# A change to a kernel

A Trainium2 kernel in raw Bass for eight cores. Each change is traced through the code before it is run; then its result is given, and at the end why.

## The inputs

From the reference program:

~~~python
kernel_name = 'mk_seq_postln_d2_jaxref_1024_30f440'
~~~

The reference program's inputs, by name, type and shape, before any split over the cores:

~~~text
L0_attn_x: float32 [8, 2048, 1024]
L0_attn_Wi: float32 [128, 1024]
L0_attn_bi: float32 [128]
L0_attn_Ws: float32 [128, 1024]
L0_attn_bs: float32 [128]
L0_attn_Wo: float32 [1024, 128]
L0_attn_bo: float32 [1024]
L0_attn_A: float32 [128, 128]
L0_attn_B: float32 [128, 128]
L0_attn_C: float32 [128, 128]
L0_ffn_gate_w: float32 [8, 1024]
L0_ffn_gate_b: float32 [8]
L0_ffn_w1: float32 [8, 1024, 4096]
L0_ffn_b1: float32 [8, 4096]
L0_ffn_w2: float32 [8, 4096, 1024]
L0_ffn_b2: float32 [8, 1024]
L1_attn_Wk: float32 [1024, 1024]
L1_attn_Wq: float32 [1024, 1024]
L1_attn_Wv: float32 [1024, 1024]
L1_attn_Wu: float32 [1024, 1024]
L1_attn_kln_w: float32 [64]
L1_attn_kln_b: float32 [64]
L1_attn_qln_w: float32 [64]
L1_attn_qln_b: float32 [64]
L1_ffn_W_r: float32 [1024, 1024]
L1_ffn_W_k: float32 [1024, 1024]
L1_ffn_W_v: float32 [1024, 1024]
L1_ffn_mu_r: float32 [1024]
L1_ffn_mu_k: float32 [1024]
~~~

## The kernel

This version passes the check below. Parts that the changes do not touch are left out, as marked.

~~~python
import contextlib
import numpy as np
import concourse.bass as bass
import concourse.mybir as mybir
from concourse.bass_utils import run_bass_kernel_spmd
F32 = mybir.dt.float32
BF16 = mybir.dt.bfloat16
U32 = mybir.dt.uint32
AF = mybir.ActivationFunctionType
ALU = mybir.AluOpType
AX = mybir.AxisListType
T = 2048
D = 1024
NE = 8
CAP = 640
HALF = CAP // 2
XTRA = T - CAP
ROWS = NE * T
MAIN = NE * CAP
NTILE = T // 128
EPS = 1e-5
LIM = 40.0
SEG = 64
NSEG = T // SEG
TOL = 2.0 ** -6
HELD = ("dma_start", "indirect_dma_start", "dma_start_transpose")
ENGS = ("tensor", "scalar", "vector", "sync", "gpsimd")
def build():
    nc = bass.Bass("TRN2", target_bir_lowering=False)
    def din(name, shape, dtype=F32):
        return nc.dram_tensor(name, list(shape), dtype, kind="ExternalInput").ap()
    def scratch(name, shape, dtype):
        return nc.dram_tensor(name, list(shape), dtype, kind="Internal").ap()
# ... lines 34 to 49 left out
    out_d = nc.dram_tensor("out", [T, D], F32, kind="ExternalOutput").ap()
# ... lines 51 to 61 left out
    def place(name, shape, dtype, off):
        per = int(np.prod(shape[1:])) * mybir.dt.size(dtype)
        assert off + per <= 212832, (name, off, per)
        return nc.alloc_sbuf_tensor_at(name, list(shape), dtype, offset=base + off)[:]
# ... lines 66 to 74 left out
    LG = place("LG", [128, NTILE, NE], F32, OM + 2048)
# ... lines 76 to 79 left out
    MX = place("MX", [128, NTILE], F32, OM + 3200)
# ... lines 81 to 95 left out
    OF = OH + 32768
# ... lines 97 to 108 left out
    AT = place("AT", [128, 128], BF16, OY + 6144)
    BT = place("BT", [128, 128], BF16, OY + 6400)
    CN = place("CN", [128, 128], BF16, OY + 6656)
# ... lines 112 to 152 left out
    ps = nc.psum_tensor("ps", [128, 8, 512], F32).__enter__()[:]
# ... lines 154 to 159 left out
    def E(eng, method, *args, w=(), s=None, n=1, **kw):
        need = []
        for tok in w:
            if tok is None:
                continue
            sn, v = tok
            if seen[eng].get(sn, 0) < v:
                seen[eng][sn] = v
                need.append(tok)
        if s is not None:
            s = side[0] + s
            cnt[s] = cnt.get(s, 0) + n
        into[eng].append((method, args, kw, need, s, n))
        return (s, cnt[s]) if s is not None else None
    def DV(method, *args, w=(), **kw):
        return E("vector", method, *args, w=w, s="v", **kw)
    def AC(method, *args, w=(), **kw):
        return E("scalar", method, *args, w=w, s="a", **kw)
    def GP(method, *args, w=(), **kw):
        return E("gpsimd", method, *args, w=w, s="g", **kw)
    def MM(*args, w=(), inc=False, s="p", **kw):
        in_array[0] = None
        return E("tensor", "matmul", *args, w=w, s=(s if inc else None), skip_group_check=True, **kw)
    in_array = [None]
    def hold(name, weights):
        if in_array[0] != name:
            E("tensor", "ldweights", weights)
            in_array[0] = name
    def held(out, weights, rhs, w, s):
        return E("tensor", "held_", out, weights, rhs, w=w, s=s)
    def DMA(eng, sem, out, in_, w=(), **kw):
        return E(eng, "dma_start", out=out, in_=in_, w=w, s=sem, n=16, **kw)
    def V(s):
        return (side[0] + s, cnt.get(side[0] + s, 0))
    @contextlib.contextmanager
    def only_if(flag_ap, tok, name):
        before = tuple((k, v) for k, v in cnt.items() if k[0] != "~")
        kept = {e: dict(seen[e]) for e in ENGS}
        for e in ENGS:
            inner = []
            E(e, "if_", flag_ap, inner, w=(tok,))
            kept[e][tok[0]] = max(kept[e].get(tok[0], 0), tok[1])
            into[e] = inner
        side[0] = "~" + name + "_"
        for e in ENGS:
            E(e, "wait_", w=before)
        yield
        done = tuple((k, v) for k, v in cnt.items() if k.startswith(side[0]))
        for e in ENGS:
            E(e, "wait_", w=done)
            into[e] = ops[e]
            seen[e] = kept[e]
        side[0] = ""
    def chain():
        last = [None]
        def X(eng, method, *args, **kw):
            dma = method in HELD
            last[0] = E(eng, method, *args, w=(last[0],), s="d" + eng[:2] if dma else own[eng], n=16 if dma else 1,
                        **kw)
        return X
# ... lines 220 to 233 left out
    for nt in range(4):
# ... lines 235 to 243 left out
    def in_tile(d, i):
        return d[i * 128:(i + 1) * 128, :]
# ... lines 246 to 264 left out
    def cast_x(nt):
        cast[nt, 0] = DV("tensor_copy", xTb[nt][:, 0:4, :], xTf[nt][:, 0:4, :], w=(t_xf[nt, 0],))
        cast[nt, 2] = GP("tensor_copy", xTb[nt][:, 6:8, :], xTf[nt][:, 6:8, :], w=(t_xf[nt, 1],))
        cast[nt, 1] = DV("tensor_copy", xTb[nt][:, 4:6, :], xTf[nt][:, 4:6, :], w=(t_xf[nt, 1],))
    def xb(nt, k):
        return cast[nt, 0 if k < 4 else 1 if k < 6 else 2]
# ... lines 271 to 276 left out
    def sp_mm(nt, k):
        def f():
            st["sp", nt] = MM(ps[:, 4, :], WsB[:, k, :], xTb[nt][:, k, :], start=(k == 0), stop=(k == 7),
                              w=(t_lw2, xb(nt, k), st.get(("spe", nt - 1))), inc=(k == 7))
        return f
    def sp_ev(nt):
        def f():
            lo = nt * 512
            t0 = DV("tensor_scalar", spf[:, lo:lo + 512], ps[:, 4, :], bs, None, ALU.add,
                    w=(st["sp", nt], t_bib, t_lc))
            st["spe", nt] = DV("tensor_copy", spb[:, lo:lo + 512], spf[:, lo:lo + 512], w=(t0,))
        return f
    def c_mm(S, nt, k, bank, name, free=None):
        def f():
            b = ps[:, bank, :]
            lo = nt * 512
            last = 10 if nt == 0 and name != "c1" else 9
            if k < 8:
                t = MM(b, BWi[:, k, :], xTb[nt][:, k, :], start=(k == 0), stop=False, w=(t_bwi, xb(nt, k), free))
            elif k == 8:
                t = MM(b, BT, bib, start=False, stop=False, w=(t_bib,))
            elif k == 9 and nt == 0:
                t = MM(b[:, NSEG:512], AT, spb[:, 0:512 - NSEG], start=False, stop=True, w=(st["spe", 0], t_lw2),
                       inc=(k == last))
            elif k == 9:
                t = MM(b, AT, spb[:, lo - NSEG:lo + 512 - NSEG], start=False, stop=True, w=(st["spe", nt],), inc=True)
            else:
                t = MM(b[:, 1:NSEG], AT, spb[:, T - NSEG:T - 1], start=False, stop=True, w=(st["spe", 3],), inc=True)
            if k == last:
                S[name, nt] = t
# ... lines 307 to 315 left out
    def load_w1(e, c, w=()):
        t_w1[e, c] = DMA("gpsimd", f"w1{c}", W1[:, c].rearrange("p k h -> p (k h)"), w1_d[e, c], w=w)
    def load_w2(e, c, w=()):
        t_w2[e, c] = DMA("gpsimd", f"w2{c}", W2[:, 2 * c:2 * c + 2].rearrange("p k o -> p (k o)"), w2_d[e, c], w=w)
    def bound():
        for j in range(4):
            op = ALU.max if j % 2 == 0 else ALU.add
            t = DV("tensor_reduce", lns[:, j:j + 1], lnr[:, j * 64:(j + 1) * 64], AX.X, op,
                   apply_absolute_value=True, w=(t_ln,))
        t = DV("scalar_tensor_tensor", lns[:, 4:5], lns[:, 0:1], 8.0, lns[:, 1:2], ALU.mult, ALU.add, w=(t,))
        t = DV("scalar_tensor_tensor", lns[:, 5:6], lns[:, 2:3], 8.0, lns[:, 3:4], ALU.mult, ALU.add, w=(t,))
        t = DV("tensor_tensor", lns[:, 6:7], lns[:, 4:5], lns[:, 5:6], ALU.mult, w=(t,))
        t = DV("tensor_scalar", lns[:, 7:8], lns[:, 6:7], 8.0 * LIM, None, ALU.is_gt, w=(t,))
        st["fl2"] = DV("tensor_copy", flag[0:1, 1:2], lns[:, 7:8], w=(t,))
    def three(dst, src, n, t, shape):
        r = [x[:, 0:n].rearrange("p (c e) -> p c e", e=NE) if shape else x[:, 0:n] for x in g24]
        t = DV("tensor_copy", dst(0), src, w=(t,))
        t = DV("tensor_tensor", r[0], src, dst(0), ALU.subtract, w=(t,))
        t = DV("tensor_copy", dst(1), r[0], w=(t,))
        t = DV("tensor_tensor", r[1], r[0], dst(1), ALU.subtract, w=(t,))
        return DV("tensor_copy", dst(2), r[1], w=(t,))
    def cast_o():
        st["cn"] = DV("tensor_copy", CN, CNf, w=(t_lw3f,))
        st["wo"] = GP("tensor_copy", WoB, WoF, w=(t_lw3f,))
        st["g3"] = three(lambda r: gw3[:, :, r, :], gwT, 64, t_lc, True)
    def woc():
        for j in range(2):
            t = MM(ps[:, 6 + j, :], CN, WoB[:, j * 512:(j + 1) * 512], start=True, stop=True,
                   w=(st["cn"], st["wo"], t_bwi), inc=(j == 1))
        st["woc"] = DV("tensor_copy", WoC, ps[:, 6:8, :], w=(t,))
    def woc_t():
        for c in range(8):
            t = MM(ps[:, 6 + c // 4, (c % 4) * 128:(c % 4 + 1) * 128], WoB[:, c * 128:(c + 1) * 128], CN, start=True,
                   stop=True, w=(st["woc"],), inc=(c == 7))
        st["wct"] = DV("tensor_copy", WoCT, ps[:, 6:8, :], w=(t,))
# ... lines 351 to 364 left out
    def at(t, f):
        sched.setdefault(t, []).append(f)
    def spread(items, t0, t1):
        for j, f in enumerate(items):
            at(t0 + (t1 - t0) * j // len(items), f)
    for nt in range(1, 4):
# ... lines 371 to 389 left out
    def post(S, nx):
        def load_x(i, tok=None):
            S["lx", i] = DMA("sync", f"lt{i % nx}", xt[i % nx], in_tile(x_d, i), w=(tok,))
        def store_x(i):
            S["x1s", i] = DMA("sync", f"sx{i % nx}", in_tile(x1_d, i), xt[i % nx], w=(S["x1", i],))
        def tile_z(i, after, act):
# ... lines 396 to 398 left out
            def mm(j, k):
                def f():
                    if j == 0 and k == 0:
                        S["st", i] = DV("tensor_tensor", stb[:, sl], tanh[:, sl], spf[:, sl], ALU.add,
                                        w=(S["h", i], st["spe", 3]))
                    if k == 0:
                        MM(ps[:, b + j, :], stb[:, sl], WoC[:, j * 512:(j + 1) * 512], start=True, stop=False,
                           w=(S["st", i], st["woc"], S.get(("zf", b)), S["h", 15] if after else None))
                    else:
                        S["zm", i] = MM(ps[:, b + j, :], ones_b[0:3, :], b3[:, j * 512:(j + 1) * 512], start=False,
                                        stop=True, w=(st["b3"], st["b30"], t_cb), inc=(j == 1))
                return f
# ... lines 411 to 424 left out
            def root(t, s):
                t = DV("tensor_scalar", ve[:, i:i + 1], mv[:, i, 1:2], s, EPS, ALU.mult, ALU.add, w=(t,))
                S["rs", i] = GP("tensor_tensor", rs[:, i:i + 1], ve[:, i:i + 1], mhalf[:, 0:1], ALU.pow, w=(t, t_mh))
            if act:
                S["root", i] = lambda: root(S["sq", i], 1.0 / D)
            return [mm(0, 0), mm(0, 1), mm(1, 0), mm(1, 1)], add
        def tile_all(i, act=False):
            mms, add = tile_z(i, True, act)
            for f in mms:
                f()
            add()
        def tile_n(i, act):
            z, o = xt[i % nx], x1b[i % 12]
            sc = S.get(("scg", i // 4 - 3))
            if ("root", i) in S:
                S["root", i]()
            if act:
                t = DV("scalar_tensor_tensor", nmr[:, i:i + 1], mv[:, i, 0:1], -1.0, rs[:, i:i + 1], ALU.mult,
                       ALU.mult, w=(S["rs", i],))
                S["x1b", i] = AC("activation", o, z, AF.Identity, bias=nmr[:, i:i + 1], scale=rs[:, i:i + 1],
                                 w=(t, sc))
                S["x1", i] = AC("activation", z, z, AF.Identity, bias=nmr[:, i:i + 1], scale=rs[:, i:i + 1],
                                w=(S["x1b", i],))
            else:
                S["x1", i] = DV("tensor_scalar", z, z, mv[:, i, 0:1], rs[:, i:i + 1], ALU.subtract, ALU.mult,
                                w=(S["rs", i],))
                S["x1b", i] = DV("tensor_copy", o, z, w=(S["x1", i], sc))
            store_x(i)
            if i + nx < NTILE:
                S["lx", i + nx] = DMA("sync", f"lt{i % nx}", z, in_tile(x_d, i + nx), w=(S["x1s", i], S["x1b", i]))
        def gate_x(nt):
            for k in range(8):
                t = MM(ps[0:8, 4 + nt % 2, :], gwT[:, k, :], xTf[nt][:, k, :], start=(k == 0), stop=(k == 7),
                       w=(S.get(("xf", nt)), S.get(("xg", nt - 2)), t_lc, st["sg"], S["h", 15]), inc=(k == 7))
            S["xgm", nt] = t
            S["xg", nt] = AC("activation", xgE[nt % 2], ps[0:8, 4 + nt % 2, :], AF.Identity, bias=boG,
                             w=(t, S.get(("xt", nt - 2))))
        def gate_y(nt):
            bank = 6 + nt % 2
            for i in range(4):
                b = ps[:, bank, i * NE:(i + 1) * NE]
                for r in range(3):
                    MM(b, stb[:, (4 * nt + i) * 128:(4 * nt + i + 1) * 128], G3[:, r, :], start=(r == 0), stop=False,
                       w=(st["G3"], S["st", 4 * nt + 3], S["h", 15], S.get(("rf", nt - 2)), S.get("ff")))
                t = MM(b, xgE[nt % 2][:, i * 128:(i + 1) * 128], I8, start=False, stop=True, w=(S["xg", nt], t_lc),
                       inc=(i == 3))
            S["lg", nt] = S["xt", nt] = t
        def route(nt):
            i0, n = 4 * nt, 4
            bank = 6 + nt % 2
            ts = slice(i0, i0 + n)
            L, o0, o1, M = LG[:, ts], ohs[0][:, ts], ohs[1][:, ts], Mall[:, ts]
            a, b, c, d = (tm[j][:, 0:n] for j in range(4))
            mx = tm[4][:, 0:n]
            v1, v2, vA, vB = (tv[j][:, 0:n] for j in range(4))
            def ex(x):
                return x.unsqueeze(2).broadcast_to([128, n, NE])
            def al(x):
                return x.unsqueeze(1).broadcast_to([128, n, NE])
# ... lines 484 to 511 left out
            t0 = DV("tensor_tensor", a, r, al(eoff), ALU.add, w=(t,))
            t = S["rf", nt] = DV("scalar_tensor_tensor", b, r, float(CAP), al(kadd), ALU.is_ge, ALU.mult)
            t = DV("tensor_tensor", c, a, b, ALU.add, w=(t,))
            for k, o in enumerate((o0, o1)):
# ... lines 516 to 519 left out
        def scatter(i):
            for k in range(2):
                S["sc", i] = E("gpsimd", "indirect_dma_start", out=xg_d,
                               out_offset=bass.IndirectOffsetOnAxis(ap=posU[:, i, k:k + 1], axis=0),
                               in_=x1b[i % 12], in_offset=None, w=(S["pos"], S["x1b", i], t_zf), s=f"sc{i // 4}", n=16)
            if i % 4 == 3:
                S["scg", i // 4] = S["sc", i]
        def ends():
            t = MM(ps[:, 7, 128:136], ones_b, Mc[:, NTILE, :], start=True, stop=True, w=(S["mc"], S["rf", 3]), inc=True)
            t = DV("reduce_max", flagf[:, 0:1], ps[:, 7, 128:136], AX.X, w=(t,))
            t = DV("tensor_scalar", flagf[:, 1:2], flagf[:, 0:1], float(CAP), None, ALU.is_gt, w=(t,))
# ... lines 531 to 534 left out
            t = DV("tensor_reduce", gs[0], ge[1], AX.X, ALU.add, w=(t,))
            t = DV("reciprocal", gs[1], gs[0], w=(t,))
            for k in range(2):
                t1 = DV("tensor_tensor", ge[2], ge[1], ohs[k], ALU.mult, w=(t,))
# ... lines 539 to 559 left out
    for c in range(4):
        at(40 + c, lambda c=c: load_w1(0, c, (t_xf[3, 1], st["cn"], st["wo"], t_lw2)))
    for i in range(ahead):
        mms, add = tile_z(i, False, False)
# ... lines 564 to 566 left out
        if i > 0:
            at(75 + 10 * i, lambda i=i: tile_n(i - 1, False))
    for n in range(128):
        sweep, s_ = divmod(n, 64)
# ... lines 571 to 574 left out
        if n > 0:
# ... lines 576 to 579 left out
            hold("AT", AT)
            w.append(held(o, AT, rhs, (("ac", n),), "sc_p"))
        if sweep:
            dst = tanh[:, s_ * NSEG:(s_ + 1) * NSEG]
        else:
            dst = t1[:, s_ % 2, :] if s_ < 63 else e1[:, 1:NSEG + 1]
        t = E("scalar", "activation", dst, o, AF.Tanh, w=w, s="ac")
        if sweep and s_ % 4 == 3:
            st["h", s_ // 4] = t
        for f in sched.pop(n, ()):
# ... lines 590 to 617 left out
    with only_if(flag[0:1, 2:3], st["fl3"], "s"):
        in_array[0] = None
        S = {}
        for nt in range(4):
# ... lines 622 to 639 left out
        for nt in range(4):
# ... lines 641 to 658 left out
    def mlp(e, row0, nst, xsrc, tx, tk, t_w1, t_w2):
# ... lines 660 to 662 left out
        for hb in range(32):
            bk = 2 * (hb % 2)
            for k in range(8):
                for h in range(nh):
                    tk["m1", e, hb] = MM(ps[:, bk + h, 0:hw], W1[:, hb // 2, k, (hb % 2) * 128:(hb % 2 + 1) * 128],
                                         xsrc[:, k, h * hw:(h + 1) * hw], start=(k == 0), stop=(k == 7),
                                         w=(tx, t_w1[e, hb // 2], tk.get(("a", bk))),
                                         inc=(k == 7 and h == nh - 1))
            tk["a", bk] = tk["h", hb] = AC(
                "activation", hT[:, hb, 0:n].rearrange("p (h c) -> p h c", h=nh), ps[:, bk:bk + nh, 0:hw], AF.Relu,
                bias=b1c[:, e * 32 + hb:e * 32 + hb + 1], w=(tk["m1", e, hb], t_vscan, t_pscan, t_gscan, t_gate) + t_x1all)
            yield ("m1", hb)
        for s in range(nst):
            bk = 4 + 2 * (s % 2)
            for kb in range(32):
                for h in range(2):
                    t = MM(ps[:, bk + h, :], hT[:, kb, s * 128:(s + 1) * 128], W2[:, kb, h * 512:(h + 1) * 512],
                           start=(kb == 0), stop=(kb == 31),
                           w=(tk["h", kb], t_w2[e, kb // 2], tk.get(("y", bk))),
                           inc=(h == 1 and (kb == 31 or (s == nst - 1 and kb % 2 == 1))))
                if s == nst - 1 and kb % 2 == 1:
                    tk["m2", e, kb // 2] = t
                    yield ("m2", kb // 2)
# ... lines 686 to 692 left out
    def load_b2(e, w=()):
        tk["b2", e] = DMA("sync", "b2", b2r, b2_d[e:e + 1, :].partition_broadcast(128), w=w)
    x1p = x1_d.rearrange("(s k) d -> k s d", k=NSEG)
    def load_xg(e, w=()):
        tk["xg", e] = E("sync", "dma_start_transpose", out=xgT[e % 2], in_=xg_d[e * CAP:(e + 1) * CAP, :],
                        w=w + t_scat + (t_vscan, t_gscan, t_gate), s=f"xg{e % 2}", n=16)
# ... lines 699 to 705 left out
    with only_if(flag[0:1, 0:1], t_fl, "x"):
        X = chain()
# ... lines 708 to 743 left out
    def center_load(j):
        m, k, h = j // 16, j // 2 % 8, j % 2
        src = (WqT_d, WkT_d)[m]
        st["wl", j] = DMA("sync", "wl", wqf, src[k * 128:(k + 1) * 128, h * 512:(h + 1) * 512],
                          w=(st.get(("wc", j - 1)), t_vscan, t_gate, t_pscan))
    def center_run(j):
        m, k, h = j // 16, j // 2 % 8, j % 2
        v = wqf.rearrange("p (h s) -> p h s", s=64)
        t = DV("tensor_reduce", wsum, v, AX.X, ALU.add, w=(st["wl", j], st.get(("wc", j - 1))))
        t = DV("tensor_scalar", wsum, wsum, 1.0 / 64, None, ALU.mult, w=(t,))
        t = DV("tensor_tensor", wqc.rearrange("p (h s) -> p h s", s=64), v,
               wsum.unsqueeze(2).broadcast_to([128, 8, 64]), ALU.subtract, w=(t, st.get(("ws", j - 1))))
        st["wc", j] = t
        st["ws", j] = DMA("sync", "ws", wc_d[m, k * 128:(k + 1) * 128, h * 512:(h + 1) * 512], wqc, w=(t,))
    for e in range(NE):
        if e + 1 < NE:
            load_xg(e + 1, w=(tk.get(("m1", e - 1, 31)),))
        for ev, j in mlp(e, e * CAP, CAP // 128, xgT[e % 2], tk["xg", e], tk, t_w1, t_w2):
            if ev == "y":
                if j > 0:
                    center_run(4 * e + j - 1)
                if j < 4:
                    center_load(4 * e + j)
                elif e + 1 < NE:
                    load_b2(e + 1, w=(tk["yv", e],))
            if ev == "m1" and j % 2 == 1 and e + 1 < NE:
                load_w1(e + 1, j // 2, w=(tk["m1", e, j],))
            if ev == "m2" and e + 1 < NE:
                load_w2(e + 1, j, w=(tk["m2", e, j],))
    WvS = place("WvS", [128, 8, D], BF16, 0)
    WqS = place("WqS", [128, 8, D], BF16, 16384)
    WkS = place("WkS", [128, 8, D], BF16, 32768)
    CH = (49152, 57344, OB, OY)
    x2T = [place(f"x2T{i}", [128, 8, 512], BF16, CH[i]) for i in range(4)]
    QT = [place(f"QT{g}", [128, T], BF16, O2 + g * 4096) for g in range(8)]
    KT = [place(f"KT{g}", [128, T], BF16, O2 + 32768 + g * 4096) for g in range(8)]
# ... lines 780 to 783 left out
    OR = OH + 49152
# ... lines 785 to 789 left out
    OL = OM + 3712
    lst = [place(f"lst{i}", [128, 2, 6], F32, OL + i * 64) for i in range(2)]
    lsm = [place(f"lsm{i}", [128, 4], F32, OL + 128 + i * 32) for i in range(2)]
    l1 = {}
    nln = [0]
    def ln_stats(z, w):
        j = nln[0] % 2
        nln[0] += 1
        b, m = lst[j], lsm[j]
        DV("bn_stats", b[:, 0, :], z[:, 0:512], w=(w, l1.get(("ln", j))))
        t = DV("bn_stats", b[:, 1, :], z[:, 512:1024])
        t = DV("bn_aggr", m[:, 0:2], b, w=(t,))
        t2 = DV("tensor_scalar", m[:, 2:3], m[:, 1:2], EPS, None, ALU.add, w=(t,))
        t3 = GP("tensor_tensor", m[:, 3:4], m[:, 2:3], mhalf[:, 0:1], ALU.pow, w=(t2,))
        return m[:, 0:1], m[:, 3:4], t3, j
    t_m1 = tk["m1", NE - 1, 31]
# ... lines 806 to 812 left out
    t_cb2 = DMA("sync", "cb2", cb2, cb_d[:, 384:640], w=(t_m2,))
    t_one = GP("memset", Vg[:, :, :, 64:128], 1.0, w=(t_m2,))
    def fetch(i):
        DMAi = i % 3
# ... lines 817 to 820 left out
        l1["y", i, 1] = ("cyb%d" % (i % 2), 16 * (i // 2 + 1))
        both = []
        for rows in (ROWS, MAIN):
            both.append([dict(out=dst, out_offset=None, in_=yb_d[0:rows, :],
                              in_offset=bass.IndirectOffsetOnAxis(ap=posN[:, i, k:k + 1], axis=0), sem=l1["y", i, k])
                         for k, dst in enumerate((yA[i % 3], yB[i % 2]))])
        E("gpsimd", "gather_", flag[0:1, 0:1], both,
          w=(t_m2, l1.get(("z", i - 3)), l1.get(("z", i - 2)), t_fl, t_pos) + t_y)
    def combine(i):
        z = x1c[i % 3]
        t = DV("scalar_tensor_tensor", z, yA[i % 3], gateN[:, i, 0:1], z, ALU.mult, ALU.add,
               w=(l1["x1", i], l1["y", i, 0], t_pos))
        t = l1["z", i] = DV("scalar_tensor_tensor", z, yB[i % 2], gateN[:, i, 1:2], z, ALU.mult, ALU.add,
                            w=(t, l1["y", i, 1]))
        mu, rs_, t, j = ln_stats(z, t)
        t = DV("tensor_scalar", z, z, mu, rs_, ALU.subtract, ALU.mult, w=(t,))
        l1["ln", j] = t
        l1["x2s", i] = DMA("sync", f"sx2{i % 3}", x2_d[i * 128:(i + 1) * 128, :], z, w=(t,))
        l1["x2b", i] = AC("activation", x2b[i % 2], z, AF.Copy, w=(t, l1.get(("tr", i - 2)), t_yv, t_m2))
    def transp(i, src, dst, key):
        pb = ps[:, 6 + i % 2, :].bitcast(BF16)
        for c in range(8):
            t = E("tensor", "transpose", pb[:, c * 128:(c + 1) * 128], src[:, c * 128:(c + 1) * 128], ident,
                  w=(l1[key, i], l1.get(("te", i - 2)), t_yv), s="p" if c == 7 else None)
        l1["tr", i] = t
        l1["te", i] = AC("activation", dst, pb.rearrange("p (c q) -> p c q", c=8), AF.Copy, w=(t,))
    def v_tile(i):
        for j in range(2):
            for k in range(8):
                t = MM(ps[:, 4 + j, :], x2T[i // 4][:, k, (i % 4) * 128:(i % 4 + 1) * 128],
                       WvS[:, k, j * 512:(j + 1) * 512], start=(k == 0), stop=(k == 7),
                       w=(l1["te", i], t_wv, l1.get(("ve", i - 1)), t_yv), inc=(j == 1 and k == 7))
        l1["ve", i] = AC("activation", Vg[:, i].rearrange("p g (j s) -> p g j s", j=3)[:, :, 0:3:2, :],
                         ps[:, 4:6, :].rearrange("p b (g j s) -> p (b g) j s", j=2, s=64), AF.Copy, w=(t,))
    nu = [0]
    pend = []
    def qk_tail(u, dst, wS, bS, tfree):
        b, m = u % 2, u % 3
        t = MM(ps[:, 3, :], blk, sq[b], start=True, stop=True, w=(l1["sq", u], t_cb2, l1.get(("qn", u - 1))),
               inc=True)
        t = l1["qn", u] = AC("activation", rsd[b], ps[:, 3, :], AF.Ln, bias=epsc, w=(t, l1.get(("qs", u - 2))))
        t = l1["qe", u] = AC("activation", rsd[b], rsd[b], AF.Exp, scale=-0.5, w=(t,))
        t = DV("scalar_tensor_tensor", dst, ps[:, m, :], wS, rsd[b], ALU.mult, ALU.mult,
               w=(t, l1["sq", u]) + tfree)
        l1["qs", u] = t
        l1["q", u] = DV("tensor_scalar", dst, dst, bS, None, ALU.add, w=(t,))
    def qk_unit(W, tw, g, nt, dst, wS, bS, tfree=()):
        u = nu[0]
        nu[0] += 1
        b, m = u % 2, u % 3
        for k in range(8):
            if k == 4 and pend:
                qk_tail(*pend.pop())
            t = MM(ps[:, m, :], W[:, k, g * 128:(g + 1) * 128], x2T[nt][:, k, :], start=(k == 0), stop=(k == 7),
                   w=(tw, l1["te", 4 * nt + 3], l1.get(("qs", u - 3)), tk["a", 0], tk["a", 2]), inc=(k == 7))
        l1["sq", u] = AC("activation", sq[b], ps[:, m, :], AF.Square, w=(t,))
        pend.append((u, dst[:, nt * 512:(nt + 1) * 512], wS, bS, tfree))
    def front(i):
        combine(i)
        if i + 2 < NTILE:
            fetch(i + 2)
    def back(i):
        transp(i, x2b[i % 2], x2T[i // 4][:, :, (i % 4) * 128:(i % 4 + 1) * 128], "x2b")
        v_tile(i)
# ... lines 885 to 890 left out
    for nt in range(4):
# ... lines 892 to 901 left out
        for nt in range(4):
# ... lines 903 to 907 left out
    PT = [place(f"PT{i}", [128, 1024], BF16, i * 2048) for i in range(4)]
    stg = [place(f"stg{i}", [128, T], F32, 8192 + i * 8192) for i in range(2)]
    recB = [place(f"recB{i}", [128, T], F32, 24576 + i * 8192) for i in range(2)]
    sumC = [place(f"sumC{i}", [128, 16], F32, OM + 2048 + i * 64) for i in range(2)]
    rC = [place(f"rC{i}", [128, 16], F32, OM + 2176 + i * 64) for i in range(2)]
    qz = [place(f"qz{i}", [128, T], BF16, (40960, 45056, OR, OR + 4096)[i]) for i in range(4)]
    aoT = [place(f"aoT{g}", [128, T], BF16, CH[g // 2] + (g % 2) * 4096) for g in range(8)]
    with only_if(flag[0:1, 1:2], st["fl2"], "z"):
        X = chain()
# ... lines 917 to 926 left out
        for h in range(16):
            g, odd = h // 2, h % 2
            p0 = 64 * odd
            hs = slice(p0, p0 + 64)
            for qt in range(NTILE):
                qs = slice(qt * 128, (qt + 1) * 128)
                for j in range(qt // 4 + 1):
                    hi = min((j + 1) * 512, (qt + 1) * 128)
# ... lines 935 to 968 left out
            r = 0 if odd else 64
            X("vector", "tensor_copy", stg[0], ps[:, 4:8, :])
            X("sync", "dma_start", out=sumC[0], in_=stg[0][r:r + 1, :])
            X("vector", "reciprocal", rC[0], sumC[0])
            X("sync", "dma_start", out=rc_d[h].rearrange("(p j) -> p j", j=16), in_=rC[0])
            X("sync", "dma_start", out=recB[0][hs, :], in_=rc_d[h:h + 1, :].partition_broadcast(64))
            X("vector", "tensor_tensor", aoT[g][hs, :], stg[0][hs, :], recB[0][hs, :], ALU.mult)
        for g in range(8):
            X("sync", "dma_start", out=ao_d[g], in_=aoT[g])
            X("vector", "memset", QT[g], 0.0)
    at1 = {}
    steps = []
    for h in range(16):
        for half in range(2):
            for kt in range(8 * (half + 1)):
                steps.append((h, half, kt))
    later = {}
    t_qz = GP("memset", qz[0][64:128, :], 0.0, w=(t_qk, t_pqk, l1["qe", nu[0] - 1]))
    t_qz = GP("memset", qz[1][0:64, :], 0.0)
    t_qz = GP("memset", qz[2][64:128, :], 0.0)
    t_qz = GP("memset", qz[3][0:64, :], 0.0)
    def pad_q(h):
        hs = slice(64 * (h % 2), 64 * (h % 2) + 64)
        at1["qz", h] = GP("tensor_copy", qz[h % 4][hs, :], QT[h // 2][hs, :],
                          w=(t_qk, t_pqk, l1["qe", nu[0] - 1], at1.get(("sl", h - 4))))
    def s_mm(i):
        h, half, kt = steps[i]
        g, p0 = h // 2, 64 * (h % 2)
        c0 = max(half * 1024, kt * 128)
        sl = i % 2
        for j in (2 * half, 2 * half + 1):
            lo = max(c0, j * 512)
            hi = (j + 1) * 512
            if lo < hi:
                t = MM(ps[:, 2 * sl + j - 2 * half, lo - j * 512:512], KT[g][:, kt * 128:(kt + 1) * 128],
                       qz[h % 4][:, lo:hi], start=True, stop=True,
                       w=(t_qk, at1["qz", h], t_qz, at1.get(("ex", i - 2)), l1["qe", nu[0] - 1]),
                       inc=(j == 2 * half + 1))
        o = c0 - half * 1024
        at1["s", i] = at1["sl", h] = t
        at1["ex", i] = AC("activation", PT[i % 4][:, o:1024],
                          ps[:, 2 * sl:2 * sl + 2, :].rearrange("p b c -> p (b c)")[:, o:1024], AF.Exp, scale=0.125,
                          w=(t, at1.get(("av", i - 4)), t_pqk))
        if kt * 128 >= half * 1024:
            at1["mk", i] = DV("tensor_tensor", PT[i % 4][:, o:o + 128], PT[i % 4][:, o:o + 128], maskB, ALU.mult,
                              w=(at1["ex", i],))
    def av_mm(i):
        h, half, kt = steps[i]
        g, odd = h // 2, h % 2
        un = 2 * h + half
        c0 = max(half * 1024, kt * 128)
        js = [j for j in (2 * half, 2 * half + 1) if c0 < (j + 1) * 512]
        for j in reversed(js):
            lo = max(c0, j * 512)
            t = MM(ps[:, 4 + 2 * (un % 2) + j - 2 * half, lo - j * 512:512], Vg[:, kt, g, 64 * odd:64 * odd + 128],
                   PT[i % 4][:, lo - half * 1024:(j + 1) * 512 - half * 1024], start=(kt == 0), stop=(kt == 4 * j + 3),
                   w=(at1["ex", i], at1.get(("mk", i)) if c0 >= j * 512 else None, at1.get(("ev", un - 2)),
                      l1["te", NTILE - 1], l1["te", NTILE - 2], t_one) + t_comb, inc=(j == js[0]))
        at1["av", i] = t
        if kt == 8 * (half + 1) - 1:
            at1["ev", un] = DV("tensor_copy", stg[h % 2][:, half * 1024:(half + 1) * 1024],
                               ps[:, 4 + 2 * (un % 2):6 + 2 * (un % 2), :].rearrange("p b c -> p (b c)"),
                               w=(t, at1.get(("ao", h - 2)), t_pqk))
            if half == 1:
                r = 0 if odd else 64
                at1["d1", h] = DMA("sync", f"d1{h % 2}", sumC[h % 2], stg[h % 2][r:r + 1, :],
                                   w=(at1["ev", un], at1.get(("rc", h - 2)), t_pqk))
                later.setdefault(i + 6, []).append(lambda: av_rec(h))
                later.setdefault(i + 14, []).append(lambda: av_norm(h))
    def av_rec(h):
        t = at1["rc", h] = DV("reciprocal", rC[h % 2], sumC[h % 2], w=(at1["d1", h], at1.get(("d2", h - 2))))
        at1["d2", h] = DMA("sync", f"d2{h % 2}", rc_d[h].rearrange("(p j) -> p j", j=16), rC[h % 2], w=(t,))
        p0 = 64 * (h % 2)
        at1["d3", h] = DMA("sync", f"d3{h % 2}", recB[h % 2][p0:p0 + 64, :], rc_d[h:h + 1, :].partition_broadcast(64),
                           w=(at1["d2", h], at1.get(("ao", h - 2))))
    def av_norm(h):
        p0 = 64 * (h % 2)
        at1["ao", h] = (DV if h == 15 else GP)("tensor_tensor", aoT[h // 2][p0:p0 + 64, :], stg[h % 2][p0:p0 + 64, :],
                          recB[h % 2][p0:p0 + 64, :], ALU.mult, w=(at1["d3", h],))
    Wu = place("Wu", [128, 8, D], BF16, O2)
    Wkf = place("Wkf", [128, 8, D], BF16, O2 + 16384)
    Wr = place("Wr", [128, 8, D], BF16, O2 + 32768)
    Wvf = place("Wvf", [128, 8, D], BF16, O2 + 49152)
    ns = len(steps)
    for h in range(3):
        pad_q(h)
    for i in range(ns + 2):
        if i < ns:
            h, half, kt = steps[i]
            if half == 0 and kt == 4 and h + 3 < 16:
                pad_q(h + 3)
            s_mm(i)
            h, half, kt = steps[i]
            if half == 1 and kt == 15 and h in (7, 15):
                for nm, dst, src in (("fu", Wu, WuT_d), ("fr", Wr, WrT_d)) if h == 7 else (
                        ("fk", Wkf, WkfT_d), ("fv", Wvf, WvfT_d)):
                    l1[nm] = DMA("gpsimd", nm, dst, src.rearrange("(c p) m -> p c m", p=128), w=(at1["s", i],))
        if i > 1:
            av_mm(i - 2)
        for f in later.pop(i, ()):
            f()
    for i in sorted(later):
        for f in later[i]:
            f()
    t_ao = (at1["ao", 13], at1["ao", 14])
    t_ao7 = (at1["ao", 14], at1["ao", 15])
    t_av = at1["av", ns - 1]
    t_ex = at1["ex", ns - 1]
    with only_if(flag[0:1, 1:2], st["fl2"], "zz"):
        X = chain()
        for g in range(8):
            X("sync", "dma_start", out=aoT[g], in_=ao_d[g])
    x3f = [place(f"x3f{i}", [128, D], F32, i * 4096) for i in range(8)]
    xk = place("xk", [128, 8, 512], BF16, 32768)
    ka = place("ka", [128, 8, 512], BF16, 40960)
    x3T = place("x3T", [128, 8, T], BF16, OH)
    xr = place("xr", [128, 8, 512], BF16, OH + 32768)
    x2t = [place(f"x2t{i}", [128, D], F32, OH + 40960 + i * 4096) for i in range(2)]
    x3b = [place(f"x3b{i}", [128, D], BF16, OH + 49152 + i * 2048) for i in range(2)]
    rf = [place(f"rf{i}", [128, D], F32, OH + 53248 + i * 4096) for i in range(2)]
    rl = place("rl", [128, 512], BF16, OM + 2048)
    f = {}
    def x2_fetch(i):
        f["x2", i] = DMA("sync", f"fx{i % 2}", x2t[i % 2], x2_d[i * 128:(i + 1) * 128, :],
                         w=(t_av, l1["x2s", 13], l1["x2s", 14], l1["x2s", 15], f.get(("z3", i - 2))))
    lst = [place(f"lstf{i}", [128, 2, 6], F32, OM + 1536 + i * 64) for i in range(4)]
    lsm = [place(f"lsmf{i}", [128, 4], F32, OM + 1792 + i * 32) for i in range(4)]
    nslot = [0]
    sfree = {0: t_ex, 1: t_ex, 2: (at1["ev", 30], at1["ev", 31])}
    def both(x):
        return x if isinstance(x[0], tuple) else (x,)
    def slot():
        s_ = nslot[0] % 3
        nslot[0] += 1
        return s_
    def ln_rows(z, t_in):
        j = nln[0] % 4
        nln[0] += 1
        b, m = lst[j], lsm[j]
        DV("bn_stats", b[:, 0, :], z[:, 0:512], w=(t_in, f.get(("ln", j)), t_ao7[0], t_ao7[1]))
        t = DV("bn_stats", b[:, 1, :], z[:, 512:1024])
        t = DV("bn_aggr", m[:, 0:2], b, w=(t,))
        t = DV("tensor_scalar", m[:, 2:3], m[:, 1:2], EPS, None, ALU.add, w=(t,))
        t = GP("tensor_tensor", m[:, 3:4], m[:, 2:3], mhalf[:, 0:1], ALU.pow, w=(t,))
        t = DV("scalar_tensor_tensor", m[:, 2:3], m[:, 0:1], -1.0, m[:, 3:4], ALU.mult, ALU.mult, w=(t,))
        return m[:, 3:4], m[:, 2:3], t, j
    wslot = {}
    def wu_mm(i, gs):
        if i not in wslot:
            wslot[i] = slot()
        s_ = wslot[i]
        b = 2 * s_
        for j in range(2):
            for g in gs:
                t = MM(ps[:, b + j, :], aoT[g][:, i * 128:(i + 1) * 128], Wu[:, g, j * 512:(j + 1) * 512],
                       start=(g == 0), stop=(g == 7), w=(t_ao7 if g == 7 else t_ao) + (l1["fu"],) + both(sfree[s_]),
                       inc=(j == 1 and g == 7))
        return t
    def wu_tile(i, t):
        s_ = wslot[i]
        b = 2 * s_
        z = x3f[i % 8]
        t = DV("tensor_tensor", z, ps[:, b:b + 2, :], x2t[i % 2], ALU.add,
               w=(t, f["x2", i], f.get(("no", i - 8)), t_ao7[0], t_ao7[1]))
        sfree[s_] = f["z3", i] = t
        if i + 2 < NTILE:
            x2_fetch(i + 2)
        sc, sh, t, j = ln_rows(z, t)
        l1["x3b", i] = AC("activation", x3b[i % 2], z, AF.Identity, bias=sh, scale=sc,
                          w=(t, f.get(("tr", i - 2)), t_av))
        f["x3", i] = f["ln", j] = AC("activation", z, z, AF.Identity, bias=sh, scale=sc, w=(l1["x3b", i],))
    def x3_transp(i):
        pb = ps[:, 6 + i % 2, :].bitcast(BF16)
        for c in range(8):
            t = E("tensor", "transpose", pb[:, c * 128:(c + 1) * 128], x3b[i % 2][:, c * 128:(c + 1) * 128], ident,
                  w=(l1["x3b", i], f.get(("te", i - 2)), at1["ev", 31], at1["ev", 30]), s="p" if c == 7 else None)
        f["tr", i] = t
        f["te", i] = AC("activation", x3T[:, :, i * 128:(i + 1) * 128],
                        pb.rearrange("p (c q) -> p c q", c=8), AF.Copy, w=(t, t_av))
    def mix(nt, which, cs=range(8)):
        dst, mu, busy, sub = ((xk, muk, f.get(("km", nt - 1)), DV), (xr, mur, f.get(("rm", nt - 1)), GP))[which]
        lo = nt * 512
        o = 1 if nt == 0 else 0
        for c in cs:
            cur, prv = x3T[:, c, lo + o:lo + 512], x3T[:, c, lo + o - 1:lo + 511]
            t = sub("tensor_tensor", dst[:, c, o:512], cur, prv, ALU.subtract, w=(f["te", 4 * nt + 3], busy, t_av))
            if nt == 0:
                DV("tensor_scalar", dst[:, c, 0:1], x3T[:, c, 0:1], mu[:, c:c + 1], None, ALU.mult,
                   w=(f["te", 4 * nt + 3], t_av))
            f["mx", which, nt, c] = DV("scalar_tensor_tensor", dst[:, c, o:512], dst[:, c, o:512], mu[:, c:c + 1], prv,
                                       ALU.mult, ALU.add, w=(t,))
    def k_part(nt):
        for o in range(8):
            if o % 2 == 0:
                s_ = slot()
                old = both(sfree[s_])
            b = 2 * s_ + o % 2
            for c in range(8):
                t = MM(ps[:, b, :], Wkf[:, c, o * 128:(o + 1) * 128], xk[:, c, :], start=(c == 0), stop=(c == 7),
                       w=(l1["fk"], f["mx", 0, nt, c]) + old, inc=(c == 7))
            f["km", nt] = t
            t_rl = AC("activation", rl, ps[:, b, :], AF.Relu, w=(t, f.get("kv"), t_av))
            f["kv"] = sfree[s_] = f["ka", nt, o] = DV("tensor_tensor", ka[:, o, :], ps[:, b, :], rl, ALU.mult,
                                                      w=(t_rl, f.get(("vm", nt - 1))))
            mix(nt, 1, (o,))
    def rv_tile(i):
        nt, q = i // 4, i % 4
        s_ = slot()
        for j in range(2):
            for c in range(8):
                t = MM(ps[:, 2 * s_ + j, :], xr[:, c, q * 128:(q + 1) * 128], Wr[:, c, j * 512:(j + 1) * 512],
                       start=(c == 0), stop=(c == 7), w=(l1["fr"], f["mx", 1, nt, 7]) + both(sfree[s_]),
                       inc=(j == 1 and c == 7))
        f["rm", nt] = t
        r = rf[i % 2]
        sfree[s_] = t_r = AC("activation", r, ps[:, 2 * s_:2 * s_ + 2, :], AF.Sigmoid, w=(t, f.get(("st", i - 2)), t_av))
        s_ = slot()
        for j in range(2):
            for c in range(8):
                t = MM(ps[:, 2 * s_ + j, :], ka[:, c, q * 128:(q + 1) * 128], Wvf[:, c, j * 512:(j + 1) * 512],
                       start=(c == 0), stop=(c == 7), w=(l1["fv"], f["ka", nt, c]) + both(sfree[s_]),
                       inc=(j == 1 and c == 7))
        f["vm", nt] = t
        sfree[s_] = t = DV("tensor_tensor", r, ps[:, 2 * s_:2 * s_ + 2, :], r, ALU.mult, w=(t, t_r))
        z = x3f[i % 8]
        t = GP("tensor_tensor", z, z, r, ALU.add, w=(t, f["x3", i]))
        sc, sh, t, j = ln_rows(z, t)
        t = f["no", i] = f["ln", j] = AC("activation", r, z, AF.Identity, bias=sh, scale=sc, w=(t,))
        f["st", i] = DMA("sync", f"so{i % 2}", out_d[i * 128:(i + 1) * 128, :], r, w=(t,))
    x2_fetch(0)
    x2_fetch(1)
    for i in range(3):
        wu_mm(i, range(7))
    for i in range(8):
        t = wu_mm(i, (7,) if i < 3 else range(8))
        wu_tile(i, t)
        if i > 0:
            x3_transp(i - 1)
        if i == 4:
            mix(0, 0)
    x3_transp(7)
    for nt in range(4):
        k_part(nt)
        for q in range(4):
            rv_tile(4 * nt + q)
            if nt + 1 < 4:
                mix(nt + 1, 0, (2 * q, 2 * q + 1))
            if nt < 2:
                i = 4 * nt + 8 + q
                wu_tile(i, wu_mm(i, range(8)))
                if q > 0:
                    x3_transp(i - 1)
        if nt < 2:
            x3_transp(4 * nt + 11)
    E("sync", "wait_", w=tuple(f["st", i] for i in (14, 15)))
    return realize(nc, ops)
def realize(nc, ops):
    names = set()
    def named(lst):
        for method, args, kw, need, s, n in lst:
            if s is not None:
                names.add(s)
            if method == "if_":
                named(args[1])
            if method == "gather_":
                names.update(c["sem"][0] for calls in args[1] for c in calls)
    for lst in ops.values():
        named(lst)
    sems = {nm: nc.alloc_semaphore(name="s_" + nm.replace("~", "if_")) for nm in sorted(names)}
    held = {}
    def run(eng, lst):
        for method, args, kw, need, s, n in lst:
            plain = method in HELD or method in ("wait_", "if_", "gather_")
            for sn, v in need if plain else need[:-1]:
                eng.wait_ge(sems[sn], v)
            if method == "wait_":
                continue
            if method == "gather_":
                if "val" not in held:
                    held["val"] = eng.value_load(args[0])
                for cond, calls in ((held["val"] > 0, args[1][0]), (held["val"] < 1, args[1][1])):
                    with eng.If(cond):
                        for c in calls:
                            call = {k: v for k, v in c.items() if k != "sem"}
# ... lines 1253 to 1266 left out
            else:
                ins = getattr(eng, method)(*args, **kw)
            if need and not plain:
                ins._wait_ge(sems[need[-1][0]], need[-1][1])
            if s is not None:
# ... lines 1272 to 1274 left out
        def _(e):
            run(e, ops["tensor"])
        @block.scalar
        def _(e):
            run(e, ops["scalar"])
        @block.vector
        def _(e):
            run(e, ops["vector"])
        @block.sync
        def _(e):
            run(e, ops["sync"])
        @block.gpsimd
        def _(e):
            run(e, ops["gpsimd"])
    return nc
def _prep(i):
    import ml_dtypes
    bf = ml_dtypes.bfloat16
    C = np.ascontiguousarray
    def A(k):
        return np.asarray(i[k], np.float32)
# ... lines 1296 to 1306 left out
    for j, k in enumerate(("qln_w", "qln_b", "kln_w", "kln_b")):
        cf[:, 2 + j] = np.tile(A("L1_attn_" + k), 2)
# ... lines 1309 to 1340 left out
def kernel(**inputs):
# ... lines 1342 to 1345 left out
    for b in range(8):
        m = dict(shared)
        m["x"] = np.ascontiguousarray(x[b].reshape(NSEG, SEG, D).transpose(1, 0, 2)).reshape(T, D)
        m["xT"] = np.ascontiguousarray(
            x[b].reshape(NSEG, 4, 16, 8, 128).transpose(1, 4, 3, 2, 0)).reshape(4, 128, 4096)
        in_maps.append(m)
    res = run_bass_kernel_spmd(nc, in_maps, core_ids=list(range(8)))
    return np.stack([np.asarray(r["out"]) for r in res.results]).astype(np.float32)
~~~

## The check

Each version is built for the chip and then run in the instruction-level simulator with its race detector on. The run must end, and the outputs must be finite and agree with the reference within bounds. A version can fail by a data race, a semaphore race, a deadlock, NaN or inf, wrong values, a read of memory that it has not written, or a refusal by the build. The simulator fills memory that was never written with NaN and refuses most reads of bytes that still belong to an earlier tile.

## Change 1, to the kernel above

~~~diff
--- before.py
+++ after.py
@@ -1029,7 +1029,9 @@
             at1["ev", un] = DV("tensor_copy", stg[h % 2][:, half * 1024:(half + 1) * 1024],
                                ps[:, 4 + 2 * (un % 2):6 + 2 * (un % 2), :].rearrange("p b c -> p (b c)"),
                                w=(t, at1.get(("ao", h - 2)), t_pqk))
-            if half == 1:
+            if h == 15:
+                later.setdefault(i + 3, []).append(lambda: half_norm(half))
+            elif half == 1:
                 r = 0 if odd else 64
                 at1["d1", h] = DMA("sync", f"d1{h % 2}", sumC[h % 2], stg[h % 2][r:r + 1, :],
                                    w=(at1["ev", un], at1.get(("rc", h - 2)), t_pqk))
@@ -1041,9 +1043,15 @@
         p0 = 64 * (h % 2)
         at1["d3", h] = DMA("sync", f"d3{h % 2}", recB[h % 2][p0:p0 + 64, :], rc_d[h:h + 1, :].partition_broadcast(64),
                            w=(at1["d2", h], at1.get(("ao", h - 2))))
+    def half_norm(half):
+        cs = slice(half * 1024, (half + 1) * 1024)
+        t = DV("reciprocal", stg[1][0:64, cs], stg[1][0:64, cs], w=(at1["ev", 30 + half],))
+        t = DMA("sync", f"dh{half}", recB[1][64:128, cs], stg[1][0:64, cs], w=(t, at1["ao", 13]))
+        at1["hn", half] = DV("tensor_tensor", aoT[7][64:128, cs], stg[1][64:128, cs], recB[1][64:128, cs], ALU.mult,
+                             w=(t,))
     def av_norm(h):
         p0 = 64 * (h % 2)
-        at1["ao", h] = (DV if h == 15 else GP)("tensor_tensor", aoT[h // 2][p0:p0 + 64, :], stg[h % 2][p0:p0 + 64, :],
+        at1["ao", h] = GP("tensor_tensor", aoT[h // 2][p0:p0 + 64, :], stg[h % 2][p0:p0 + 64, :],
                           recB[h % 2][p0:p0 + 64, :], ALU.mult, w=(at1["d3", h],))
     Wu = place("Wu", [128, 8, D], BF16, O2)
     Wkf = place("Wkf", [128, 8, D], BF16, O2 + 16384)
@@ -1071,7 +1079,8 @@
         for f in later[i]:
             f()
     t_ao = (at1["ao", 13], at1["ao", 14])
-    t_ao7 = (at1["ao", 14], at1["ao", 15])
+    t_ao7 = (at1["ao", 14], at1["hn", 0])
+    t_ao8 = (at1["ao", 14], at1["hn", 1])
     t_av = at1["av", ns - 1]
     t_ex = at1["ex", ns - 1]
     with only_if(flag[0:1, 1:2], st["fl2"], "zz"):
@@ -1108,9 +1117,10 @@
         DV("bn_stats", b[:, 0, :], z[:, 0:512], w=(t_in, f.get(("ln", j)), t_ao7[0], t_ao7[1]))
         t = DV("bn_stats", b[:, 1, :], z[:, 512:1024])
         t = DV("bn_aggr", m[:, 0:2], b, w=(t,))
-        t = DV("tensor_scalar", m[:, 2:3], m[:, 1:2], EPS, None, ALU.add, w=(t,))
+        DV("tensor_scalar", m[:, 2:3], m[:, 1:2], EPS, None, ALU.add, w=(t,))
+        t = DV("tensor_scalar", m[:, 0:1], m[:, 0:1], -1.0, None, ALU.mult)
         t = GP("tensor_tensor", m[:, 3:4], m[:, 2:3], mhalf[:, 0:1], ALU.pow, w=(t,))
-        t = DV("scalar_tensor_tensor", m[:, 2:3], m[:, 0:1], -1.0, m[:, 3:4], ALU.mult, ALU.mult, w=(t,))
+        t = GP("tensor_tensor", m[:, 2:3], m[:, 0:1], m[:, 3:4], ALU.mult, w=(t,))
         return m[:, 3:4], m[:, 2:3], t, j
     wslot = {}
     def wu_mm(i, gs):
@@ -1121,7 +1131,7 @@
         for j in range(2):
             for g in gs:
                 t = MM(ps[:, b + j, :], aoT[g][:, i * 128:(i + 1) * 128], Wu[:, g, j * 512:(j + 1) * 512],
-                       start=(g == 0), stop=(g == 7), w=(t_ao7 if g == 7 else t_ao) + (l1["fu"],) + both(sfree[s_]),
+                       start=(g == 0), stop=(g == 7), w=((t_ao7 if i < 8 else t_ao8) if g == 7 else t_ao) + (l1["fu"],) + both(sfree[s_]),
                        inc=(j == 1 and g == 7))
         return t
     def wu_tile(i, t):
@@ -1191,33 +1201,36 @@
         f["vm", nt] = t
         sfree[s_] = t = DV("tensor_tensor", r, ps[:, 2 * s_:2 * s_ + 2, :], r, ALU.mult, w=(t, t_r))
         z = x3f[i % 8]
-        t = GP("tensor_tensor", z, z, r, ALU.add, w=(t, f["x3", i]))
-        sc, sh, t, j = ln_rows(z, t)
+        f["sum", i] = GP("tensor_tensor", z, z, r, ALU.add, w=(t, f["x3", i]))
+    def finish(i):
+        r, z = rf[i % 2], x3f[i % 8]
+        sc, sh, t, j = ln_rows(z, f["sum", i])
         t = f["no", i] = f["ln", j] = AC("activation", r, z, AF.Identity, bias=sh, scale=sc, w=(t,))
         f["st", i] = DMA("sync", f"so{i % 2}", out_d[i * 128:(i + 1) * 128, :], r, w=(t,))
     x2_fetch(0)
     x2_fetch(1)
     for i in range(3):
         wu_mm(i, range(7))
+    parts = {4: (0, 1), 5: (2, 3), 6: (4, 5), 7: (6, 7)}
     for i in range(8):
         t = wu_mm(i, (7,) if i < 3 else range(8))
         wu_tile(i, t)
         if i > 0:
             x3_transp(i - 1)
-        if i == 4:
-            mix(0, 0)
+        mix(0, 0, parts.get(i, ()))
     x3_transp(7)
     for nt in range(4):
         k_part(nt)
         for q in range(4):
-            rv_tile(4 * nt + q)
+            i = 4 * nt + q
+            rv_tile(i)
+            if nt < 2:
+                wu_tile(i + 8, wu_mm(i + 8, range(8)))
             if nt + 1 < 4:
                 mix(nt + 1, 0, (2 * q, 2 * q + 1))
-            if nt < 2:
-                i = 4 * nt + 8 + q
-                wu_tile(i, wu_mm(i, range(8)))
-                if q > 0:
-                    x3_transp(i - 1)
+            finish(i)
+            if nt < 2 and q > 0:
+                x3_transp(i + 7)
         if nt < 2:
             x3_transp(4 * nt + 11)
     E("sync", "wait_", w=tuple(f["st", i] for i in (14, 15)))
~~~

### Trace

1. Diff in order, effects only.
 - `av_mm`: for `h == 15`, each half registers `half_norm(half)` at `later[i + 3]`; the d1/rec/norm path stays for h < 15.
 - `half_norm`: reciprocal in place on `stg[1][0:64]`, DMA to `recB[1][64:128]` on new semaphores `dh0`/`dh1`, DV product into `aoT[7][64:128]`.
 - `av_norm`: always GP. Tokens: `t_ao7` = (ao 14, hn 0), `t_ao8` = (ao 14, hn 1).
 - `ln_rows`: mean negated on DV; the shift product moves to GP.
 - `wu_mm`: g == 7 waits on `t_ao8` for i >= 8.
 - `rv_tile` is split: the norm and store go to `finish(i)`, with `f["sum", i]` as the link.
 - `mix(0, 0)` is spread over tiles 4 to 7; the nt loop becomes `rv_tile`, `wu_tile(i + 8)`, `mix`, `finish`, `x3_transp`.

2. Trips of `half_norm`. Each head has 8 + 16 = 24 steps, so head 15 has steps 360..367 (half 0) and 368..383 (half 1). `av_mm(367)` is called at loop trip 369 and registers key 370, popped one trip later. `av_mm(383)` runs at trip 385, the last, and registers 386, which the trailing `for i in sorted(later)` runs. `ao 13` comes from step 335, key 349, so it exists at 370. The lambda binds the `half` of its own call.

3. Do partitions 0..63 of `stg[1]` all hold the sum? For an odd head the stationary slice is `Vg[:, kt, g, 64:192]`, whose first 64 columns are the ones written by `t_one` and whose last 64 are V. Every partition 0..63 therefore holds the same row sum, and the DMA places its reciprocal at 64..127. Shapes are [64, 1024] on both sides. The DVE operands in the product all start at partition 64. This closes.

4. Ordering of `half_norm`. The reciprocal waits on `ev 30 + half`; the DMA waits on the reciprocal and on `ao 13`, the last reader of `recB[1]`; the product waits on the DMA. `dh0` and `dh1` are each raised once by 16, so no increment can be confused with another.

5. Does `wu_mm` read `aoT[7]` early? Tiles 0..7 read columns 0..1023, which hn 0 wrote; tiles 8..15 read 1024..2047 and wait on hn 1. Partitions 0..63 come from ao 14, present in both tuples. Closed.

6. Reuse of the attention bytes. `x3f[4]` and `x3f[5]` are bytes 16384..24575, that is `stg[1]`; `xk` is `recB[1]`. Their writers are DV instructions behind hn 1 in the DV queue, and by tile 4 the `bn_aggr` waits of earlier tiles have required higher counts of `v` than hn 1's. `x3f[6..7]` are `recB[0]`, guarded by ao 14. Closed.

7. `ln_rows`. `m[:, 2:3]` = var + EPS waits on `bn_aggr`. The negation of `m[:, 0:1]` follows without its own wait, but the instruction before it on the same queue has already waited for the aggregate, and the two touch different columns. GP pow waits on the later DV count, then the GP product waits on pow and writes `m[:, 2:3]` = -mean * rstd. Both are SBUF operands, which GpSimd may access. The returned scale and shift match their use.

8. Spread `mix(0, 0, parts)`. It needs `f["te", 3]`, set by `x3_transp(3)` in trip 4 before the mix call. Parts 0..7 are all covered before `k_part(0)`. Closed.

9. The new nt loop, first trip: nt = 0, q = 0, i = 0. `rv_tile(0)` issues `f["sum", 0] = GP("tensor_tensor", z, z, r, ALU.add, ...)` with `z` = `x3f[0]`. Next, before `finish(0)`, comes `wu_tile(8, ...)`, whose `z = x3f[i % 8]` is also `x3f[0]`. Its guard is `f.get(("no", i - 8))` = `f.get(("no", 0))`. Who sets that key? Only `finish`, through `t = f["no", i] = ...`, and `finish(0)` is called after `wu_tile(8)` and the mix. So the lookup gives None, and `E` skips None.

10. Does another wait of that DV add order it after the GP sum? Its list is the PE token of `wu_mm(8)`, `f["x2", 8]`, None, ao 14 and hn 0. Slots: tiles 0..7 use 8, `k_part(0)` uses 4, `rv_tile(0)` takes numbers 12 and 13 (slots 0 and 1), and `wu_mm(8)` takes 14, slot 2. `sfree[2]` there is the DV product of `k_part(0)`'s last pair, which predates the sum. `x2_fetch(8)` waits on `z3 6`, also older. The DV product that feeds the sum precedes the add in the DV queue, but it is the sum's producer and says nothing about the sum's completion. VectorE and GpSimd are independent engines joined only by semaphores, as the Trainium skill's architecture page states, so the GP read and write of `x3f[0]` and the DV write of `x3f[0]` are unordered.

11. What follows on the same bytes. `wu_tile(8)` has ACT rewrite `x3f[0]` in place as `f["x3", 8]`, and `finish(0)` then runs `bn_stats` on it, waiting on `f["sum", 0]` and the statistics slot but not on `f["x3", 8]`. That is a second unordered pair, ACT write against DV read. Even under a kind schedule, the add of tile 8 has replaced the sum of tile 0 before `finish(0)`, so output rows 0..127 would be normalised from tile 8's data. A middle trip, i = 3, has the same collision on `x3f[3]` with tile 11; the last, i = 7, on `x3f[7]` with tile 15. For nt = 2 and 3 no `wu_tile` is called, so those trips are clean.

12. Remaining loop places. `rf[i % 2]` is rewritten by Sigmoid after `f["st", i - 2]`, which `finish(i - 2)` has set. `x3_transp(i + 7)` for q > 0 follows its own `wu_tile`. These close.

13. Weighing. The head-15 split and the statistics rewrite hold. The moved `wu_tile(i + 8)` reuses `x3f[i % 8]` while the old tile is live, because the `no` key does not exist yet. Two faults follow: unordered accesses by GP, DV and ACT, and wrong rows for tiles 0..7. The unordered pair is met first, at tile 8's add, with the race detector on, and the wrong values would appear only at the final comparison. A data race is forecast.

Verdict before the run: it fails with a data race (chance of passing: 3 in 100).

### Result

The version failed with a data race.

~~~text
RaceCondition: Single-core race (core 0)
WRITE(x3f0_242) without proper synchronization with prior op WRITE(x3f0_242) which is Pool instruction #429, but this WRITE is only synchronized with Pool instructions through #428.
Prior Instruction I-43803 :  PL TensorTensor wait:S[s_v]>=1115 out=[dt.float32@x3f0_242_set:[[1024, 128], [1, 1024]]] in=[dt.float32@x3f0_242_set:[[1024, 128], [1, 1024]], dt.float32@rf0_258_set:[[1024, 128], [1, 1024]]] op=AluOpType.add  update:S[s_g]++1
Current Instruction I-40134 : DVE TensorTensor wait:S[s_fx0]>=80 out=[dt.float32@x3f0_242_set:[[1024, 128], [1, 1024]]] in=[dt.float32@ps_set+2048:[[4096, 128], [1, 1024]], dt.float32@x2t0_254_set:[[1024, 128], [1, 1024]]] op=AluOpType.add  update:S[s_v]++1
~~~

## Trying a fix

Steps 9 and 10 found it: Pool #429 (I-43803) is tile 0's sum into x3f0, and I-40134, with s_fx0>=80 and slot 2 at ps+2048, is wu_tile(8), covered only through #428. finish(i) must precede wu_tile(i + 8), registering `no`; wu_mm(i + 8) may stay early.

~~~diff
--- before.py
+++ after.py
@@ -1226,8 +1226,10 @@
             rv_tile(i)
             if nt < 2:
-                wu_tile(i + 8, wu_mm(i + 8, range(8)))
+                t = wu_mm(i + 8, range(8))
             if nt + 1 < 4:
                 mix(nt + 1, 0, (2 * q, 2 * q + 1))
             finish(i)
+            if nt < 2:
+                wu_tile(i + 8, t)
             if nt < 2 and q > 0:
                 x3_transp(i + 7)
~~~

The add of tile i + 8 now waits for the ACT norm of tile i, which follows the sum through the Pool products, so both accesses and rows close. No slot() call falls between wu_mm and wu_tile, and mix and finish wait on nothing from tile i + 8, so no cycle appears. The remaining risk is a second fault that the first race hid, in the later trips or the rewritten statistics; their waits were traced and close. Chance of passing: 93 in 100.

The patched version passed the check.

The run confirms the reordering; the patched version was not run on a chip. The patch cures the fault: the `no` token of tile i exists when `wu_tile(i + 8, t)` looks it up. It gives up issuing tile i + 8's add ahead of `finish(i)`; only `wu_mm(i + 8, range(8))` and `mix` stay between `rv_tile(i)` and `finish(i)`. The head-15 and statistics hunks passed with it, but no run tested either alone.

## Why change 1 failed

The rule is in the code: `x3f[i % 8]` may be rewritten only after the `no` token of tile i - 8. Before the change `rv_tile(4 * nt + q)` set that token itself, ahead of `wu_tile`. A chip would be harmed: the Trainium skill's architecture page has engines joined only by semaphores, and program order itself put tile 8's add ahead of `finish(0)`, which had yet to read tile 0's sum.

The trace in hindsight. The forecast was right, and by the real cause. Steps 9 and 10 decided it: the missing `no` key, then the absence of any other wait on the sum.

The second fault of step 11, ACT rewriting `x3f[0]` against `bn_stats` in `finish(0)` and rows normalised from tile 8's data, was not run to its end, because the first race stopped the simulator. By the code it is real: none of the waits of `bn_stats` in `finish(0)` covers `f["x3", 8]`. The patched version does not have it, since `wu_tile(8, t)` comes after `finish(0)`. Its pass also supports the closings of steps 2 to 8 in the simulator, as it keeps those hunks.

To carry over. When a function is split and its tail is issued later, list the tokens the tail sets and check that each `.get(...)` lookup of them still comes after the setting call, or that another wait gives the same order, since a missing key silently drops the wait on a reused buffer.
